# A change to a kernel

A Trainium2 kernel in raw Bass for eight cores. Each change is traced through the code before it is run; then its result is given, and at the end why.

## The inputs

From the reference program:

~~~python
kernel_name = 'mk_seq_postln_d4_jaxref_r8_7d17a3'
~~~

The reference program's inputs, by name, type and shape, before any split over the cores:

~~~text
L0_attn_x: float32 [16, 256, 128]
L0_attn_Wq: float32 [128, 128]
L0_attn_bq: float32 [128]
L0_attn_Wdown: float32 [128, 32]
L0_attn_bdown: float32 [32]
L0_attn_Wup: float32 [32, 256]
L0_attn_bup: float32 [256]
L0_attn_Wout: float32 [128, 128]
L0_attn_bout: float32 [128]
L0_ffn_wg1: float32 [128, 32]
L0_ffn_bg1: float32 [32]
L0_ffn_wg2: float32 [32, 8]
L0_ffn_w_in: float32 [8, 128, 256]
L0_ffn_w_out: float32 [8, 256, 128]
L1_attn_w_down_q: float32 [64, 128]
L1_attn_w_down_kv: float32 [64, 128]
L1_attn_w_up_q: float32 [1024, 64]
L1_attn_w_up_k: float32 [1024, 64]
L1_attn_w_up_v: float32 [1024, 64]
L1_attn_w_out: float32 [128, 1024]
L1_attn_ln_scale: float32 [128]
L1_attn_ln_bias: float32 [128]
L1_ffn_g_shared: float32 [128]
L1_ffn_W1_s: float32 [2, 128, 512]
L1_ffn_b1_s: float32 [2, 512]
L1_ffn_W2_s: float32 [2, 512, 128]
L1_ffn_b2_s: float32 [2, 128]
L1_ffn_g_routed: float32 [128]
L1_ffn_W1_r: float32 [8, 128, 512]
L1_ffn_b1_r: float32 [8, 512]
L1_ffn_W2_r: float32 [8, 512, 128]
L1_ffn_b2_r: float32 [8, 128]
L1_ffn_centroids: float32 [128, 8]
L2_attn_in_proj_w: float32 [512, 128]
L2_attn_conv_w: float32 [256, 4]
L2_attn_conv_b: float32 [256]
L2_attn_x_proj_w: float32 [40, 256]
L2_attn_dt_proj_w: float32 [256, 8]
L2_attn_dt_proj_b: float32 [256]
L2_attn_A_log: float32 [256, 16]
L2_attn_D: float32 [256]
L2_attn_out_proj_w: float32 [128, 256]
L2_ffn_shared_w1: float32 [512, 128]
L2_ffn_shared_w2: float32 [128, 512]
L2_ffn_experts_w1: float32 [8, 512, 128]
L2_ffn_experts_w2: float32 [8, 128, 512]
L2_ffn_gate_w: float32 [8, 128]
L3_attn_Wq: float32 [128, 128]
L3_attn_bq: float32 [128]
L3_attn_Wk: float32 [128, 128]
L3_attn_bk: float32 [128]
L3_attn_Wv: float32 [128, 128]
L3_attn_bv: float32 [128]
L3_attn_Wo: float32 [128, 128]
L3_attn_bo: float32 [128]
L3_ffn_w_gate: float32 [352, 128]
L3_ffn_w_up: float32 [352, 128]
L3_ffn_w_down: float32 [128, 352]
~~~

## The kernel

This version passes the check below. Parts that the changes do not touch are left out, as marked.

~~~python
from collections import namedtuple
from contextlib import ExitStack
import concourse.bass as bass
from concourse import mybir
F32, F32R, BF16 = mybir.dt.float32, mybir.dt.float32r, mybir.dt.bfloat16
ALU = mybir.AluOpType
ACT = mybir.ActivationFunctionType
AX = mybir.AxisListType
P = 128
NCORES = 8
SEQS, T, D = 16, 256, 128
S = SEQS // NCORES
NTOK = S * T
KC = T // P
NTILE = NTOK // P
# ... lines 16 to 21 left out
class Room(ExitStack):
# ... lines 23 to 25 left out
    def __call__(self, name, shape, dt=F32):
        return self.enter_context(self.nc.sbuf_tensor(f"{self.tag}_{name}", shape, dt, side=self.side))
class Chain:
    def __init__(self, eng, sem):
        self.eng, self.sem, self.k = eng, sem, 0
    def __call__(self, ins):
        self.k += 1
        ins.then_inc(self.sem, 1)
# ... lines 34 to 38 left out
class Tail:
# ... lines 40 to 42 left out
        self.cols = slice(s * T, (s + 1) * T)
        def sem(name):
            return prog.semaphore(f"{room.tag}_{name}{s}")
# ... lines 46 to 70 left out
    def act(self, act):
        act.wait_ge(self.xt_ps, 1)
        act.activation(self.prog.XH[:, self.cols], self.turn_ps, ACT.Copy).then_inc(self.xh_kept, 1)
# ... lines 74 to 120 left out
class Program:
    def __init__(self, nc, ins, out):
        self.nc, self.ins, self.out = nc, ins, out
        self.group_sems = []
    def build(self):
        nc = self.nc
        with ExitStack() as c:
# ... lines 128 to 130 left out
            self.idF = c.enter_context(nc.sbuf_tensor("idF", [P, P], F32))
# ... lines 132 to 202 left out
    def norm_stats(self, link, y, st, mv, ve, n, eps):
        v = self.nc.vector
        for t in range(n):
            ins = v.bn_stats(st[:, t, :], y[:, t, :])
# ... lines 207 to 209 left out
        for t in range(n):
            ins = v.bn_aggr(mv[:, t, :], st[:, t, :])
# ... lines 212 to 214 left out
    def load_x(self, first):
# ... lines 216 to 220 left out
        def sync(sp):
            sp.dma_start(xt_in, I["xt"]).then_inc(xt_loaded, 16)
            first.sync(sp)
            sp.dma_start(self.idF[:], I["ident"]).then_inc(self.ident_loaded, 16)
# ... lines 225 to 231 left out
        def scalar(act):
            first.scalar(act, 0)
            act.wait_ge(xt_loaded, 16)
            act.activation(self.XH[:], xt_in, ACT.Copy).then_inc(self.x_high, 1)
# ... lines 236 to 242 left out
    def head_attention(self, sb):
        nc, I, ps = self.nc, self.ins, self.ps
        H, DH, DL = 16, 8, 32
        SCALE = 1.0 / float(DH) ** 0.5
        def sem(name):
            return self.semaphore("a0_" + name)
# ... lines 249 to 267 left out
        def setup_scalar(act, part):
            if part == 0:
                act.dma_start(w_in[:], I["a0_w"]).then_inc(w_loaded, 16)
            else:
                act.wait_ge(up_loaded, 16)
                act.activation(uh[:], up_in[:], ACT.Copy).then_inc(up_high, 1)
# ... lines 274 to 283 left out
        def main(load):
# ... lines 285 to 292 left out
            bA, bB, bC, bD = ([ps[4 * s + n] for s in range(S)] for n in range(4))
# ... lines 294 to 318 left out
            def gpsimd(pool, ahead):
                load.gpsimd(pool)
                for s in range(S):
                    for k in range(2):
                        pool.wait_ge(products[s], k + 1)
                        pool.tensor_tensor(qkv[s][:, k, :], rope_t[s][:, 2 * k, :], rope_t[s][:, 2 * k + 1, :],
                                           ALU.add).then_inc(qk_done[s], 1)
# ... lines 326 to 334 left out
            def scalar(act, ahead):
                load.scalar(act)
                act.wait_ge(tables_loaded, TABLES)
                for s in range(S):
                    act.wait_ge(lat_ps[s], 1)
                    act.activation(lat_h[s][:], bB[s][0:DL, 0:T], ACT.Identity, bias=vec[0:DL, 2:3]).then_inc(lat_half[s], 1)
                for s in range(S):
                    for t in range(KC):
# ... lines 343 to 346 left out
                        act.activation(key_view(n), tok[n][:, D:2 * D].rearrange("p (g d) -> p g d", g=H),
                                       ACT.Copy).then_inc(tok_kept, 1)
                for s in range(S):
                    act.wait_ge(v_ps[s], 1)
                    act.activation(qkv[s][:, 2, :], bB[s][:, T:2 * T], ACT.Identity, bias=vec[:, 5:6]).then_inc(v_done[s], 1)
                ahead(act, slice(0, 1))
                for n in SHIFTED:
                    act.wait_ge(shifted, at(SHIFTED, n))
                    act.activation(pe_[:, n, :, :], s_[:, n, :, :], ACT.Exp, scale=SCALE).then_inc(exp_done, 1)
                    if n == SHIFTED[-2]:
                        ahead(act, slice(1, None))
                for s in range(S):
                    act.wait_ge(ont_ps[s], 1)
                    act.activation(ot[s][:], bB[s][:, 0:T], ACT.Copy).then_inc(ont_kept[s], 1)
                for s in range(S):
                    tail[s].act(act)
            def tensor(pe, ahead):
# ... lines 364 to 369 left out
                def latents():
# ... lines 371 to 379 left out
                    for s in range(S):
                        nc.tensor.matmul(bB[s][0:DL, 0:T], down_h, x_parts(s)[1], start=False, stop=True).then_inc(lat_ps[s], 1)
# ... lines 382 to 384 left out
                def raised(s, r, out):
                    cols = slice(r * D, (r + 1) * D)
                    return mm3(nc, out, uh[:, cols], ul[:, cols], lat_h[s][:], lat_l[s][:])
                def keys(s):
                    pe.wait_ge(lat_split[s], 1)
                    raised(s, 0, bC[s][:, 0:T])
                    raised(s, 1, bC[s][:, T:2 * T]).then_inc(k_ps[s], 1)
# ... lines 392 to 447 left out
                for s in range(S):
                    raised(s, 2, bB[s][:, T:2 * T]).then_inc(v_ps[s], 1)
# ... lines 450 to 464 left out
            def vector(dve, ahead):
# ... lines 466 to 470 left out
                for s in range(S):
                    dve.wait_ge(lat_half[s], 1)
                    v.scalar_tensor_tensor(lat_l[s][:], bB[s][0:DL, 0:T], vec[0:DL, 2:3], lat_h[s][:].bitcast(F32),
                                           ALU.add, ALU.subtract).then_inc(lat_split[s], 1)
                def rope(s, k):
# ... lines 476 to 479 left out
                    v.scalar_tensor_tensor(rope_t[s][:, 2 * k + 1, :], bank[s][:, T:2 * T], vec[:, 3 * k + 1:3 * k + 2],
                                           sin, ALU.add, ALU.mult).then_inc(products[s], 1)
# ... lines 482 to 507 left out
                def pv_products(n):
                    dve.wait_ge(exp_done, at(SHIFTED, n))
                    v.tensor_reduce(den[:, n, :], pe_[:, n, :, :], AX.X, ALU.add).then_inc(dchain, 1)
# ... lines 511 to 517 left out
                    else:
# ... lines 519 to 521 left out
                        v.tensor_reduce(out_view(n), prod[:, n, :].rearrange("p (h d g) -> p h d g", h=H, d=DH), AX.X,
                                        ALU.add).then_inc(dchain, 1)
# ... lines 524 to 561 left out
    def mixture(self, sb, router, act_fn, n_shared, ht, rms=False, biases=False, turned=True,
                high_by="scalar"):
        nc, I, ps, tag = self.nc, self.ins, self.ps, sb.tag
        NR = 8
# ... lines 566 to 568 left out
        NB = NTOK
# ... lines 570 to 576 left out
        GK = 32
# ... lines 578 to 580 left out
        def sem(name):
            return self.semaphore(f"{tag}_{name}")
        wr_in, wrh, wrl = sb("wr_in", [P, R]), sb("wrh", [P, R], F32R), sb("wrl", [P, R], F32R)
        rank = sb("rank", [P, NR])
        sel = sb("sel", [2 * GK, NR * P], F32R)
# ... lines 586 to 608 left out
        def setup_scalar(act):
            for e in range(EARLY):
                act.wait_ge(first_loaded[e], 16)
                act.activation(w_h[:, e, :], w_in[:, e, :], ACT.Copy).then_inc(first_high, 1)
# ... lines 613 to 615 left out
            act.activation(wrh[:], wr_in[:], ACT.Copy).then_inc(wr_high, 1)
# ... lines 617 to 622 left out
        def setup_gpsimd(pool):
            pool.dma_start(sel[:], I[f"{tag}_sel"]).then_inc(sel_loaded, 16)
# ... lines 625 to 638 left out
        def main():
# ... lines 640 to 646 left out
            if rms:
                st, mv, ve, rs, xn = (sb("st", [P, NTILE, 6]), sb("mv", [P, NTILE, 2]), sb("ve", [P, NTILE]),
                                      sb("rs", [P, NTILE]), sb("xn", [P, NTILE, D]))
                RH, RL = sb("RH", [P, 2, NB], F32R), sb("RL", [P, 2, NB], F32R)
# ... lines 651 to 688 left out
            def gpsimd(pool, ahead):
# ... lines 690 to 693 left out
                if rms:
                    pool.wait_ge(sse, 1)
                    pool.tensor_tensor(rs[:], ve[:], self.mhalf[:, 0:NTILE], ALU.pow).then_inc(rrs, 1)
                for e in range(NE):
# ... lines 698 to 700 left out
                    if acc_count(r) > 1 and 0 <= r < NR - 1:
                        pool.wait_ge(o_read, r + 1)
                        pool.wait_ge(acc_done, acc_count(r) - 1)
                        pool.tensor_tensor(acc[:], acc[:], tmp[:, r % 2, :], ALU.add).then_inc(acc_done, 1)
# ... lines 705 to 709 left out
            def scalar(act, ahead):
                def split(e):
# ... lines 712 to 715 left out
                    act.activation(w_h[:, e % WR, :], w_in[:, e % RAW, :], ACT.Copy).then_inc(w_high, 1)
# ... lines 717 to 719 left out
                def score():
                    act.wait_ge(shifted, 1)
                    act.activation(te[:], ta[:], ACT.Sigmoid if router == "sigmoid" else ACT.Exp).then_inc(exp_done, 1)
                if router != "mlp":
                    score()
                if rms:
                    act.wait_ge(rnt_ps, 1)
                    for g in range(2):
                        act.activation(RH[:, g, :], ps[bG][:], ACT.Copy, scale=gains[:, g:g + 1]).then_inc(rh_done, 1)
                for k in range(NU):
# ... lines 730 to 737 left out
                    if rounded_by_scalar(k):
# ... lines 739 to 741 left out
                        act.activation(hh[:, k % HR, :], hidden, ACT.Copy).then_inc(h_high_act, 1)
                    if k == GT:
                        act.wait_ge(gt_ps, 1)
                        act.activation(gst[:], ps[bR][0:2 * GK, :], ACT.Copy).then_inc(gt_high, 1)
                    for r in range(NR):
                        if gate_at(r) == k:
# ... lines 748 to 750 left out
                            act.activation(gsb[:, r % GB, :], ps[bG][:], ACT.Copy).then_inc(gbc_kept, 1)
# ... lines 752 to 754 left out
                    if n_shared and k == n_shared * ht + LAG - 1:
# ... lines 756 to 759 left out
                        act.activation(acc[:], ps[bO[0]][:], ACT.Copy).then_inc(acc_done, 1)
# ... lines 761 to 763 left out
            def tensor(pe, ahead):
# ... lines 765 to 795 left out
                def gate(r):
# ... lines 797 to 802 left out
                    nc.tensor.matmul(ps[bG][:], sel[:, r * P:(r + 1) * P], gst[:], start=True, stop=True).then_inc(gbc_ps, 1)
# ... lines 804 to 853 left out
                def turn_out(s, src, stop):
                    for t in range(KC):
                        cols = slice(s * T + t * P, s * T + (t + 1) * P)
# ... lines 857 to 869 left out
            def vector(dve, ahead):
# ... lines 871 to 916 left out
                def gated(r):
# ... lines 918 to 923 left out
                    if r == NR - 1:
                        for s in range(S):
                            cols = slice(s * T, (s + 1) * T)
                            v.tensor_tensor(out[:, cols], src[:, cols], gsb[:, r % GB, cols], ALU.mult).then_inc(last_gated, 1)
# ... lines 928 to 940 left out
                if rms:
                    link(self.norm_stats(link, self.X, st, mv, ve[:], NTILE, 1.1920929e-07))
                    link(v.tensor_tensor(st[:, :, 0], mv[:, :, 0], mv[:, :, 0], ALU.mult))
                    v.tensor_tensor(ve[:], ve[:], st[:, :, 0], ALU.add).then_inc(sse, 1)
# ... lines 945 to 994 left out
    def latent_attention(self, sb):
        nc, I, ps = self.nc, self.ins, self.ps
# ... lines 997 to 1011 left out
        def sem(name):
            return self.semaphore("a1_" + name)
# ... lines 1014 to 1017 left out
        sel_in, sel = sb("sel_in", [P, 2 * P]), sb("sel", [P, 2 * P], F32R)
# ... lines 1019 to 1027 left out
        def setup_scalar(act):
            for n in range(NUP):
                act.wait_ge(up_loaded[n], 16)
                act.activation(UH[:, n, :], up_in[:, n, :], ACT.Copy).then_inc(up_high, 1)
            act.wait_ge(loaded, 80)
            act.activation(wdh[:], wd_in[:], ACT.Copy).then_inc(wd_high, 1)
# ... lines 1034 to 1047 left out
        def main():
# ... lines 1049 to 1051 left out
            RT, NP = 4, 6
# ... lines 1053 to 1108 left out
            def gpsimd(pool, ahead):
                pool.wait_ge(ve_done, 1)
                pool.tensor_tensor(rs[:], ve[:], self.mhalf[:, 0:NTILE], ALU.pow).then_inc(rs_done, 1)
                for c in range(STEPS):
                    for r in range(2) if c < NG else ():
                        m = 2 * c + r
                        pool.wait_ge(rt_done, m + 1)
                        if m >= RT:
                            pool.wait_ge((qlow_done, klow_done)[r], (m - RT) // 2 + 1)
                            if r:
                                pool.wait_ge(hi_done, m - RT + 1)
                        pool.tensor_tensor(qk[:, m % RT, :], rt[:, m % RT, 0:T], rt[:, m % RT, T:2 * T], ALU.add).then_inc(add_done, 1)
# ... lines 1121 to 1137 left out
            def scalar(act, ahead):
                for i in range(S):
                    act.wait_ge(hf_done, i + 1)
                    act.activation(hh[:, i * T:(i + 1) * T], hf[:, i * T:(i + 1) * T], ACT.Copy).then_inc(hh_done, 1)
                for i in range(S):
                    act.wait_ge(c_ps, i + 1)
                    act.activation(C[:, :, i * T:(i + 1) * T], ps[bLAT[i]][:].rearrange("p (r t) -> p r t", r=2),
                                   ACT.Copy).then_inc(ch_done, 1)
                def exp(n):
# ... lines 1147 to 1149 left out
                    act.activation(pt[:, n % NP, :], ps[bST[n % 2]][:], ACT.Exp, scale=SCALE).then_inc(exp_done, 1)
                def high(g, r):
# ... lines 1152 to 1155 left out
                    act.activation((QH, KH)[r][:, g % RQK, :], qk[:, m % RT, :], ACT.Copy).then_inc(hi_done, 1)
                def turned(w):
# ... lines 1158 to 1162 left out
                    act.activation(ot[:, j:j + 2, :], ps[bOT[w]][:].rearrange("p (j t) -> p j t", j=2),
                                   ACT.Copy).then_inc(ot_kept, 1)
                for c in range(STEPS):
# ... lines 1166 to 1174 left out
                    if batch_at(c) is not None:
# ... lines 1176 to 1179 left out
                        act.activation(nm[:, b % 2, :], ps[bM][:, 0:T], ACT.Copy).then_inc(nm_kept, 1)
                    for i, k, half in values_at(c):
                        act.wait_ge(v_ps, values_before(i, k, half) + 1)
                        if i:
                            act.wait_ge(pv_done, (half + 1) * H // 2)
                        bank = bMISC if i else bPV[k]
                        act.activation(va[:, k, half * 8:(half + 1) * 8, 0:DH], ps[bank][:].rearrange("p (h d) -> p h d", d=DH),
                                       ACT.Copy).then_inc(v_kept, 1)
# ... lines 1188 to 1202 left out
            def tensor(pe, ahead):
# ... lines 1204 to 1210 left out
                for i in range(S):
                    pe.wait_ge(hl_done, i + 1)
                    cols = slice(i * T, (i + 1) * T)
# ... lines 1214 to 1217 left out
                def project(g, r):
# ... lines 1219 to 1223 left out
                    cols, col = slice(i * T, (i + 1) * T), slice(j * P, (j + 1) * P)
# ... lines 1225 to 1229 left out
                def values(i, k, half):
                    if i:
                        pe.wait_ge(v_kept, values_before(i, k, half))
# ... lines 1233 to 1239 left out
                    t, col = slice(i * T + k * P, i * T + (k + 1) * P), slice(half * 512, (half + 1) * 512)
# ... lines 1241 to 1255 left out
                def turn_maxima(b):
                    pe.wait_ge(max_done, HPB * (b + 1))
                    for t in range(KC):
                        m = nc.tensor.transpose(ps[bM][:, t * P:(t + 1) * P], negm[:, b % 2, t, :], self.idF[:])
                    m.then_inc(nm_ps, 1)
                def scores(g):
# ... lines 1262 to 1267 left out
                    for u, rows in enumerate(HEAD_ROWS):
                        nc.tensor.matmul(ps[bST[u]][:].rearrange("p (k t) -> p k t", k=KC), sel[rows, g % 2 * P:(g % 2 + 1) * P],
                                         nm[rows, b % 2, :].unsqueeze(1).broadcast_to([P // 2, KC, T]), start=True, stop=False)
                    for k in range(KC):
                        kt, cols = slice(k * P, (k + 1) * P), slice(k * T, (k + 1) * T)
                        for kk, qq in ((KH, QH), (KL, QH), (KH, QL)):
                            last = k == KC - 1 and qq is QL
                            for u, rows in enumerate(HEAD_ROWS):
                                m = nc.tensor.matmul(ps[bST[u]][:, cols], kk[rows, j, kt], qq[rows, j, :], start=False, stop=last)
# ... lines 1277 to 1291 left out
                def turn_heads(w):
# ... lines 1293 to 1296 left out
                    elif w == LAST_TURNS[0]:
# ... lines 1298 to 1303 left out
                    for e in range(2):
                        j = 2 * w % NJ + e
                        for t in range(KC):
                            m = nc.tensor.transpose(ps[bOT[w]][:, e * T + t * P:e * T + (t + 1) * P],
                                                    o[:, t, 2 * j:2 * j + 2, :].rearrange("p h d -> p (h d)"), self.idF[:])
# ... lines 1309 to 1323 left out
                for c in range(STEPS):
# ... lines 1325 to 1347 left out
                    for i, k, half in values_at(c):
                        values(i, k, half)
# ... lines 1350 to 1364 left out
            def vector(dve, ahead):
                v = nc.vector
                link = Chain(dve, chain)
                self.norm_stats(link, self.X, st, mv, ve[:], NTILE, LN_EPS).then_inc(ve_done, 1)
                dve.wait_ge(rs_done, 1)
                for t in range(NTILE):
# ... lines 1371 to 1373 left out
                for i in range(S):
                    cols = slice(i * T, (i + 1) * T)
                    v.tensor_scalar(hf[:, cols], ps[bPRE][:, cols], ln[:, 0:1], ln[:, 1:2], ALU.mult, ALU.add).then_inc(hf_done, 1)
                for i in range(S):
                    cols = slice(i * T, (i + 1) * T)
                    dve.wait_ge(hh_done, i + 1)
                    v.tensor_tensor(hl[:, cols], hf[:, cols], hh[:, cols].bitcast(F32), ALU.subtract).then_inc(hl_done, 1)
                for i in range(S):
                    cols = slice(i * T, (i + 1) * T)
                    dve.wait_ge(ch_done, i + 1)
                    for r, rows in enumerate(LO_ROWS):
                        m = v.tensor_tensor(C[rows, r, cols], ps[bLAT[i]][rows, r * T:(r + 1) * T],
                                            C[rows, r, cols].bitcast(F32), ALU.subtract)
                    m.then_inc(cl_done, 1)
                def product(g, r):
                    m = 2 * g + r
                    dve.wait_ge(qk_ps, m + 1)
                    if m >= RT:
                        dve.wait_ge(add_done, m - RT + 1)
                    v.tensor_tensor(rt[:, m % RT, :], ps[bQK[r]][:], cs[:], ALU.mult).then_inc(rt_done, 1)
                def q_low(g):
                    dve.wait_ge(hi_done, 2 * g + 1)
                    v.tensor_tensor(QL[:, g % RQK, :], qk[:, 2 * g % RT, :], QH[:, g % RQK, :].bitcast(F32),
# ... lines 1397 to 1403 left out
                def normalise(g):
                    i, j = divmod(g, NJ)
# ... lines 1406 to 1416 left out
                def quantise(n):
                    k, part = divmod(n, PIECES)
                    def scaled(ins):
                        ins.then_inc(fw_scale, 1)
# ... lines 1421 to 1462 left out
                tail[1].dve_stats(dve, link)
                tail[1].dve_norm(dve)
                tail[1].dve_low(dve)
            return Engines(sync, gpsimd, scalar, tensor, vector)
        return setup, main
    def selective_scan(self, sb):
        nc, I, ps = self.nc, self.ins, self.ps
# ... lines 1470 to 1476 stand in the diff
        w_in, wh, wl = sb("w_in", [P, 4 * P]), sb("wh", [P, 4 * P], F32R), sb("wl", [P, 4 * P], F32R)
        xp_w, dt_w, out_w = sb("xp_w", [P, NCH, P]), sb("dt_w", [P, NCH * P]), sb("out_w", [P, NCH, D])
        sel = sb("sel", [64, 2 * NST * P], F32R)
        cw, cvec, a_log, am = sb("cw", [P, NCH, KCONV]), sb("cvec", [P, NCH, 3]), sb("a_log", [P, NCH, NST]), sb("a", [P, NCH, NST])
        w_loaded, loaded, sel_loaded, w_high = (sem("weights_loaded"), sem("constants_loaded"), sem("selectors_loaded"),
                                                sem("weights_high"))
# ... lines 1483 to 1487 left out
        def setup_scalar(act):
            act.wait_ge(w_loaded, 16)
            act.activation(wh[:], w_in[:], ACT.Copy).then_inc(w_high, 1)
        def selectors_gpsimd(pool):
            pool.dma_start(sel[:], I["m2_sel"]).then_inc(sel_loaded, 16)
# ... lines 1493 to 1496 left out
            pool.wait_ge(sel_loaded, 16)
        setup = (Engines(setup_sync, setup_gpsimd, setup_scalar, idle, idle),
                 Engines(idle, selectors_gpsimd, idle, idle, idle))
        def main():
            sz, xt, delta, dx, cv = (sb(n, [P, NCH, NB]) for n in ("sz", "xt", "delta", "dx", "cv"))
            bc, bc_hi, dbl = sb("bc", [64, NB], F32R), sb("bc_hi", [64, NB], F32R), sb("dbl", [P, NB])
# ... lines 1503 to 1508 stand in the diff
            def after_first(t):
                return t.rearrange("p (s t) -> p s t", s=S)[:, :, 1:]
            xz_ps, sz_done, conv_done, xt_done = sem("xz_ready"), sem("z_silu"), sem("conv_done"), sem("x_silu")
            dbl_ps, dt_kept, bc_kept, bc_low, dp_ps = (sem("bcdt_ready"), sem("dt_kept"), sem("bc_high"), sem("bc_low"),
                                                       sem("dt_ready"))
            ab_done, en_done, rl_done, lw_done, dx_done = (sem("abs_done"), sem("exp_done"), sem("relu_done"), sem("ln_done"),
                                                           sem("delta_ready"))
            b_ps, c_ps, c_kept = sem("b_broadcast"), sem("c_broadcast"), sem("c_kept")
# ... lines 1517 to 1522 stand in the diff
            def gpsimd(pool, ahead):
                ahead(pool)
                for q in range(NQ):
                    n = q // NCH
                    pool.wait_ge(h_done, q + 1)
                    pool.wait_ge(c_kept, n + 1)
                    if q >= RC:
                        pool.wait_ge(sum_done, q - RC + 1)
                    pool.tensor_tensor(hc[:, q % RC, :], h[:, q % RH, :], cs[:, n % 2, :], ALU.mult).then_inc(hc_done, 1)
                for s in range(S):
                    tail[s].pool(pool)
            def scalar(act, ahead):
                for k in range(NCH):
                    act.wait_ge(xz_ps, NCH + k + 1)
                    act.activation(sz[:, k, :], ps[bZ[k]][:], ACT.Silu).then_inc(sz_done, 1)
                for k in range(NCH):
                    act.wait_ge(conv_done, k + 1)
                    act.activation(xt[:, k, :], cv[:, k, :], ACT.Silu, bias=cvec[:, k, 0:1]).then_inc(xt_done, 1)
                act.wait_ge(dbl_ps, 1)
                act.activation(dbl[DT, :], ps[bDBL][DT, :], ACT.Copy).then_inc(dt_kept, 1)
# ... lines 1543 to 1548 stand in the diff
                    act.activation(ab[:, k, :], ps[bDP[k]][:], ACT.Abs, bias=cvec[:, k, 1:2]).then_inc(ab_done, 1)
                for k in range(NCH):
                    act.wait_ge(ab_done, k + 1)
                    act.activation(en[:, k, :], ab[:, k, :], ACT.Exp, scale=-1.0).then_inc(en_done, 1)
                for k in range(NCH):
                    act.activation(rl[:, k, :], ps[bDP[k]][:], ACT.Relu, bias=cvec[:, k, 1:2]).then_inc(rl_done, 1)
                for k in range(NCH):
                    act.wait_ge(en_done, k + 1)
# ... lines 1557 to 1562 stand in the diff
                        act.wait_ge(dx_done, k + 1)
                    if q >= RA:
                        act.wait_ge(h_done, q - RA + 1)
                    act.activation(after_first(dA[q % RA]), after_first(delta[:, k, :]), ACT.Exp,
                                   scale=am[:, k, n:n + 1]).then_inc(dA_done, 1)
                    if k == 0:
                        act.wait_ge(c_ps, n + 1)
# ... lines 1570 to 1575 stand in the diff
                for bank, k in ((bX[0], 0), (bX[1], 1), (bZ[0], 2), (bZ[1], 3)):
                    s = slice(k * P, (k + 1) * P)
                    mm3(nc, ps[bank][:], wh[:, s], wl[:, s], self.XH[:], self.XL[:]).then_inc(xz_ps, 1)
                ahead(pe)
                for k in range(NCH):
                    pe.wait_ge(xt_done, k + 1)
                    m = nc.tensor.matmul(ps[bDBL][:], xp_w[:, k, :], xt[:, k, :], start=(k == 0), stop=(k == NCH - 1))
                m.then_inc(dbl_ps, 1)
                pe.wait_ge(dt_kept, 1)
                for k in range(NCH):
# ... lines 1586 to 1597 stand in the diff
                                     stop=True).then_inc(c_ps, 1)
# ... lines 1599 to 1608 stand in the diff
                for s in range(S):
                    tail[s].pe_residual()
                for s in range(S):
                    pe.wait_ge(y_done, s + 1)
                    for t in range(KC):
                        for k in range(NCH):
                            m = nc.tensor.matmul(tail[s].out_ps[:, t * P:(t + 1) * P],
# ... lines 1616 to 1618 left out
                self.keep_running(ps[bB[0]], 12)
                for s in range(S):
                    tail[s].pe(pe)
                self.keep_running(ps[bB[0]], 8)
            def vector(dve, ahead):
                v = nc.vector
                link = Chain(dve, chain)
                for k in range(NCH):
# ... lines 1627 to 1629 left out
                    for back in range(1, KCONV):
                        w = cw[:, k, KCONV - 1 - back:KCONV - back]
                        m = v.scalar_tensor_tensor(dst[:, :, back:], src[:, :, 0:T - back], w, dst[:, :, back:], ALU.mult, ALU.add)
# ... lines 1633 to 1636 left out
                dve.wait_ge(bc_kept, 1)
                v.tensor_tensor(bc[32:64, :], ps[bDBL][32:64, :], bc_hi[32:64, :].bitcast(F32), ALU.subtract).then_inc(bc_low, 1)
                for k in range(NCH):
                    dve.wait_ge(en_done, k + 1)
                    v.tensor_scalar(one[:, k, :], en[:, k, :], 1.0, 1.0, ALU.add, ALU.subtract).then_inc(one_done, 1)
                for k in range(NCH):
                    dve.wait_ge(rl_done, k + 1)
                    v.tensor_tensor(rl[:, k, :], rl[:, k, :], en[:, k, :], ALU.add).then_inc(sp_step, 1)
# ... lines 1645 to 1648 left out
                for k in range(NCH):
                    dve.wait_ge(lw_done, k + 1)
                    dve.wait_ge(sp_step, NCH + k + 1)
                    v.tensor_tensor(delta[:, k, :], rl[:, k, :], lw[:, k, :], ALU.add).then_inc(delta_done, 1)
                for k in range(NCH):
                    dve.wait_ge(delta_done, k + 1)
                    v.tensor_tensor(dx[:, k, :], delta[:, k, :], xt[:, k, :], ALU.mult).then_inc(dx_done, 1)
                    if k == 0:
                        dve.wait_ge(rl_done, NCH)
                        for bank in dA:
                            v.memset(bank[:, 0:NB:T], 0.0)
                        dve.wait_ge(a_exp, 1)
                        v.tensor_scalar(am[:], am[:], -1.0, None, ALU.mult).then_inc(a_neg, 1)
                def inputs(q):
# ... lines 1663 to 1681 stand in the diff
                    for k in range(NCH):
                        m = v.scalar_tensor_tensor(y[:, k, cols], xt[:, k, cols], cvec[:, k, 2:3], ps[bY[k]][:, cols],
                                                   ALU.mult, ALU.add)
                    link(m)
                    v.tensor_tensor(y[:, :, cols], y[:, :, cols], sz[:, :, cols], ALU.mult).then_inc(y_done, 1)
                for s in range(S):
                    tail[s].dve_stats(dve, link)
# ... lines 1689 to 1694 left out
    def window_attention(self, sb):
        nc, I, ps = self.nc, self.ins, self.ps
# ... lines 1697 to 1700 left out
        def sem(name):
            return self.semaphore("a3_" + name)
# ... lines 1703 to 1716 left out
        def setup_scalar(act):
            act.wait_ge(w_loaded, 16)
            act.activation(wh[:], w_in[:], ACT.Copy).then_inc(w_high, 1)
# ... lines 1720 to 1726 left out
        def main():
# ... lines 1728 to 1731 left out
            bA, bB, bC, bD = [ps[0], ps[4]], [ps[1], ps[5]], [ps[2], ps[6]], [ps[3], ps[7]]
            tail = [Tail(self, sb, s, bB[s][:, T:2 * T], None) for s in range(S)]
# ... lines 1734 to 1756 left out
            def scalar(act, ahead):
# ... lines 1758 to 1761 left out
                for s in range(S):
                    act.wait_ge(v_ps[s], 1)
                    act.activation(vp[s][:, W - 1:], bB[s][:, 0:T], ACT.Identity, bias=vec[:, 2:3]).then_inc(v_kept[s], 1)
                ahead(act)
                for s in range(S):
                    act.wait_ge(shifted[s], 1)
                    act.activation(e[s][:], e[s][:], ACT.Exp, scale=SCALE).then_inc(exp_done[s], 1)
            def tensor(pe, ahead):
# ... lines 1770 to 1773 left out
                for s in range(S):
                    xh, xl = self.XH[:, s * T:(s + 1) * T], self.XL[:, s * T:(s + 1) * T]
                    mm3(nc, bB[s][:, 0:T], wh[:, 2 * D:], wl[:, 2 * D:], xh, xl).then_inc(v_ps[s], 1)
                for s in range(S):
                    pe.wait_ge(prod_done[s], 1)
                    nc.tensor.matmul(bC[s][:], heads[:], prod[s][:, 0:2, :].rearrange("p j t -> p (j t)"), start=True, stop=True)
# ... lines 1780 to 1783 left out
                for s in range(S):
                    pe.wait_ge(den_done[s], 1)
                    for t in range(KC):
                        mm = nc.tensor.matmul(bD[s][:, t * H:(t + 1) * H], den[s][:, t * P:(t + 1) * P], self.idF[:, 0:P:DH],
                                              start=True, stop=True)
                    mm.then_inc(dent_ps[s], 1)
                for s in range(S):
                    pe.wait_ge(rec_done[s], 1)
                    for t in range(KC):
                        mm = nc.tensor.matmul(bD[s][:, T + t * P:T + (t + 1) * P],
                                              recw[s][:, t, :, :].rearrange("p h d -> p (h d)"), self.idF[:],
# ... lines 1795 to 1799 left out
                for s in range(S):
                    pe.wait_ge(on_done[s], 1)
                    for t in range(KC):
                        mm = nc.tensor.matmul(bB[s][:, T + t * P:T + (t + 1) * P], on[s][:, t * P:(t + 1) * P], wo[:],
                                              start=False, stop=(t == KC - 1))
                    mm.then_inc(tail[s].y_ps, 1)
            def vector(dve, ahead):
# ... lines 1807 to 1812 left out
                for s in range(S):
                    dve.wait_ge(s_ps[s], 1)
                    v.memset(bC[s][:, T:T + 1], PAST)
                    link(v.memset(bA[s][:, 0:2], PAST))
                    link(v.tensor_reduce(m[s][:], bC[s][:].rearrange("p (j t) -> p t j", j=2), AX.X, ALU.max))
                    link(v.tensor_tensor(m[s][:], m[s][:], bA[s][:, 0:T], ALU.max))
                    v.tensor_tensor(e[s][:, 0:2, :], bC[s][:].rearrange("p (j t) -> p j t", j=2),
                                    m[s][:].unsqueeze(1).broadcast_to([P, 2, T]), ALU.subtract)
                    v.tensor_tensor(e[s][:, 2, :], bA[s][:, 0:T], m[s][:], ALU.subtract).then_inc(shifted[s], 1)
                for s in range(S):
                    dve.wait_ge(exp_done[s], 1)
                    v.tensor_reduce(den[s][:], e[s][:].rearrange("p j t -> p t j"), AX.X, ALU.add).then_inc(den_done[s], 1)
# ... lines 1825 to 1832 left out
                for s in range(S):
                    dve.wait_ge(pv0_done[s], 1)
                    dve.wait_ge(pv_done[s], 1)
                    v.tensor_reduce(o[s][:], pv[s][:].rearrange("p j t -> p t j"), AX.X, ALU.add).then_inc(o_done[s], 1)
# ... lines 1837 to 1847 left out
    def fp4_mlp(self, sb):
        nc, I, ps = self.nc, self.ins, self.ps
        NCH = WIDE // P
# ... lines 1851 to 1853 left out
        def sem(name):
            return self.semaphore("f3_" + name)
# ... lines 1856 to 1858 left out
        def turn_weights():
            turned, kept = sem("weightsT_ready"), sem("weightsT_kept")
            banks = ps[7], ps[3], ps[7]
            def scalar(act):
                for k, (dst, bank) in enumerate(zip((wg[:], wu[:], wd[:].rearrange("p c d -> p (c d)")), banks)):
                    act.wait_ge(turned, k + 1)
                    act.activation(dst, bank[:, 0:NIP], ACT.Copy).then_inc(kept, 1)
            def tensor(pe):
                for k, bank in enumerate(banks):
                    if bank in banks[:k]:
                        pe.wait_ge(kept, banks.index(bank) + 1)
                    for j in range(NCH):
                        m = nc.tensor.transpose(bank[:, j * P:(j + 1) * P],
                                                self.wq[:, (k * NCH + j) * P:(k * NCH + j + 1) * P], self.idF[:])
                    m.then_inc(turned, 1)
                pe.wait_ge(kept, 2)
            return Engines(idle, idle, scalar, tensor, idle)
        def main():
# ... lines 1877 to 1885 left out
            xqt_ps, xqt_kept, gu_ps, silu_done, h_done = (both(sem, "xqT_ready"), both(sem, "xqT_kept"), both(sem, "gate_up_ready"),
                                                         both(sem, "silu_done"), both(sem, "h_done"))
# ... lines 1888 to 1906 left out
            def scalar(act, ahead):
                for s in range(S):
                    fp4[s].act_sign(act, self.X[:, s * KC:(s + 1) * KC, :].rearrange("p c d -> p (c d)"), NX, sign_done[s])
                def input_turned(s):
                    act.wait_ge(xqt_ps[s], 1)
                    act.activation(xqt[s][:], bank[s][0][:, 0:T], ACT.Copy).then_inc(xqt_kept[s], 1)
# ... lines 1913 to 1921 left out
                for s in range(S):
                    act.wait_ge(ss_done[s], 1)
                    act.wait_ge(h_done[s], 1)
                    fp4[s].act_sign(act, h[s][:], NH, sign_done[s])
                for s in range(S):
                    act.wait_ge(hqt_ps[s], 1)
                    act.activation(hqt[s][:, 0:2, :], bank[s][0][:].rearrange("p (c t) -> p c t", c=2), ACT.Copy)
                    act.activation(hqt[s][:, 2, :], bank[s][1][:, 0:T], ACT.Copy).then_inc(hqt_kept[s], 1)
            def tensor(pe, ahead):
# ... lines 1931 to 1948 left out
                for s in range(S):
                    pe.wait_ge(h_done[s], 1)
# ... lines 1951 to 1964 left out
            def vector(dve, ahead):
                v = nc.vector
                link = Chain(dve, chain)
                def scaled(s, n):
                    def done(ins):
                        ins.then_inc(scale_done[s], 1)
# ... lines 1971 to 1982 left out
                for s in range(S):
# ... lines 1984 to 1986 left out
                    m.then_inc(h_done[s], 1)
                for s in range(S):
                    dve.wait_ge(h_done[s], 1)
# ... lines 1990 to 2003 left out
def layout_weights(inp):
# ... lines 2005 to 2034 left out
    for tag, shared in (("f0", 0), ("f1", 2), ("f2", 1)):
        a[tag + "_rank"] = np.broadcast_to(np.arange(8, 0, -1).astype(np.float32), (P, 8))
        sel = np.zeros((2, 32, 8, P), np.float32)
# ... lines 2038 to 2064 left out
    sel = np.zeros((P, 2, P), np.float32)
# ... lines 2066 to 2076 left out
    sel = np.zeros((64, 32, P), np.float32)
    for n in range(32):
        sel[n, n] = sel[32 + n, n] = 1
# ... lines 2080 to 2093 left out
def kernel(**inputs):
# ... lines 2095 to 2101 left out
    ins = {k[3:]: nc.dram_tensor(k, v.shape, mybir.dt.from_np(v.dtype), kind="ExternalInput").ap()
# ... lines 2103 to 2107 left out
~~~

## The check

Each version is built for the chip and then run in the instruction-level simulator with its race detector on. The run must end, and the outputs must be finite and agree with the reference within bounds. A version can fail by a data race, a semaphore race, a deadlock, NaN or inf, wrong values, a read of memory that it has not written, or a refusal by the build. The simulator fills memory that was never written with NaN and refuses most reads of bytes that still belong to an earlier tile. The race detector takes semaphore waits and drains, with what follows from them, as order. Queue order serves between TensorE's matmuls and transposes, except in the row-tile case below; on another engine it does not order a compute instruction's write after an earlier compute instruction's read, whatever the distance. It also counts as data races, when nothing orders them, two engines on one PSUM bank and 32-partition quadrant, reads included; two matmuls from different row tiles of one tiling mode into one bank and quadrant; and two Pool instructions in which different Q7 cores both read or both write the same 16 partitions, the cores being counted from each operand's start partition. A wait on an engine's compute instruction covers its earlier compute instructions. Most reads of SBUF or PSUM bytes last written under another tensor's name are refused, padding included.

## Change 1, to the kernel above

~~~diff
--- before.py
+++ after.py
@@ -1470,7 +1470,8 @@
         NST, KCONV, NCH = 16, 4, 2
         NB = NTOK
         NQ = NST * NCH
-        RA, RD, RH, RC = 2, 3, 4, 3
+        RA, RD, RH, RC, RT = 2, 3, 4, 3, 2
+        BY_VECTOR = (0, 1, 4, 7, 10, 13)
         DT = slice(64, 96)
         def sem(name):
             return self.semaphore("m2_" + name)
@@ -1503,6 +1504,8 @@
             ab, en, rl, one, lw = (sb(n, [P, NCH, NB]) for n in ("abs", "en", "relu", "one", "log"))
             dbu, h, hc, cs = (sb(n, [P, k, NB]) for n, k in (("dbu", RD), ("h", RH), ("hc", RC), ("cs", 2)))
             y = sb("gated", [P, NCH, NB])
+            dxt, bt = sb("dx_turned", [P, NTILE, NCH * P]), sb("b_turned", [P, NTILE, NST])
+            turned = sb("input_turned", [P, RT, NTILE, NCH * P])
             bX, bZ, bDBL, bDP, bB, bC, bY = (4, 7), (5, 6), 0, (4, 7), (0, 1), (2, 3), (5, 6)
             tail = [Tail(self, sb, s, ps[bank][:, 0:T], ps[bank][:, T:2 * T]) for s, bank in zip(range(S), (7, 4))]
             dA = [ps[bank][:] for bank in bDP]
@@ -1517,6 +1520,14 @@
             dA_done, dbu_done, h_done, hc_done, sum_done = (sem("decay_ready"), sem("input_ready"), sem("state_ready"),
                                                            sem("readout_ready"), sem("readout_summed"))
             one_done, sp_step, delta_done = sem("one_plus_exp"), sem("softplus_step"), sem("softplus_done")
+            bt_ps, bt_kept, dxt_ps, dxt_kept = sem("bT_ready"), sem("bT_kept"), sem("dxT_ready"), sem("dxT_kept")
+            turned_done, input_ps = sem("turned_input_ready"), sem("input_back")
+            def vector_steps(n):
+                return sum(m in BY_VECTOR for m in range(n))
+            def scalar_steps(n):
+                return n - vector_steps(n)
+            def bank_users(b, n):
+                return [m for m in range(n) if m not in BY_VECTOR or m % 2 == b]
             y_done, chain, a_exp, a_neg = sem("gated_ready"), sem("dve_chain"), sem("a_exp"), sem("a_negated")
             def sync(sp, ahead):
                 ahead(sp)
@@ -1543,6 +1554,8 @@
                 act.activation(bc[0:32, :], ps[bDBL][0:32, :], ACT.Copy)
                 act.activation(bc_hi[32:64, :], ps[bDBL][32:64, :], ACT.Copy).then_inc(bc_kept, 1)
                 act.activation(am[:, 0, :], a_log[:, 0, :], ACT.Exp)
+                act.wait_ge(bt_ps, 1)
+                act.activation(bt[:], ps[bC[1]][:, 0:NTILE * NST].rearrange("p (t n) -> p t n", t=NTILE), ACT.Copy).then_inc(bt_kept, 1)
                 ahead(act)
                 for k in range(NCH):
                     act.wait_ge(dp_ps, k + 1)
@@ -1557,6 +1570,14 @@
                     act.activation(lw[:, k, :], en[:, k, :], ACT.Ln, bias=1.0).then_inc(lw_done, 1)
                 act.activation(am[:, 1, :], a_log[:, 1, :], ACT.Exp).then_inc(a_exp, 1)
                 act.wait_ge(a_neg, 1)
+                def turned_inputs(n, tiles):
+                    m = scalar_steps(n)
+                    if m >= RT:
+                        act.wait_ge(input_ps, NCH * (m - RT + 1))
+                    for t in tiles:
+                        ins = act.activation(turned[:, m % RT, t, :], dxt[:, t, :], ACT.Copy, scale=bt[:, t, n:n + 1])
+                    if tiles[-1] == NTILE - 1:
+                        ins.then_inc(turned_done, 1)
                 for q in range(NQ):
                     n, k = divmod(q, NCH)
                     if q < NCH:
@@ -1570,6 +1591,15 @@
                         if n >= 2:
                             act.wait_ge(hc_done, 2 * n - 2)
                         act.activation(cs[:, n % 2, :], ps[bC[n % 2]][:], ACT.Copy).then_inc(c_kept, 1)
+                    if q < NCH:
+                        act.wait_ge(dxt_ps, k + 1)
+                        act.activation(dxt[:, k * KC:(k + 1) * KC, :], ps[bY[k]][:].rearrange("p (t d) -> p t d", t=KC),
+                                       ACT.Copy).then_inc(dxt_kept, 1)
+                        if k == NCH - 1:
+                            act.wait_ge(dxt_kept, NCH)
+                            turned_inputs(2, range(NTILE))
+                    if n >= 1 and n + 2 < NST and n + 2 not in BY_VECTOR:
+                        turned_inputs(n + 2, range(k * KC, (k + 1) * KC))
                 for s in range(S):
                     tail[s].act(act)
             def tensor(pe, ahead):
@@ -1586,12 +1616,32 @@
                     nc.tensor.matmul(ps[bDP[k]][:], dt_w[DT, k * P:(k + 1) * P], dbl[DT, :], start=True,
                                      stop=True).then_inc(dp_ps, 1)
                 pe.wait_ge(bc_low, 1)
+                for t in range(NTILE):
+                    m = nc.tensor.matmul(ps[bC[1]][:, t * NST:(t + 1) * NST], bc[:, t * P:(t + 1) * P], sel[:, 0:NST * P:P],
+                                         start=True, stop=True)
+                m.then_inc(bt_ps, 1)
+                def bank_free(b, n):
+                    users = bank_users(b, n)
+                    if users and users[-1] in BY_VECTOR:
+                        pe.wait_ge(dbu_done, NCH * (vector_steps(users[-1]) + 1))
+                    elif users:
+                        pe.wait_ge(h_done, NCH * users[-1] + b + 1)
+                def turn_back(n, k):
+                    m = scalar_steps(n)
+                    if k == 0:
+                        pe.wait_ge(turned_done, m + 1)
+                    bank_free(k, n)
+                    for t in range(NTILE):
+                        ins = nc.tensor.transpose(ps[bB[k]][:, t * P:(t + 1) * P], turned[:, m % RT, t, k * P:(k + 1) * P], self.idF[:])
+                    ins.then_inc(input_ps, 1)
                 def broadcast(n):
-                    if n >= 2:
-                        pe.wait_ge(dbu_done, 2 * n - 2)
-                    elif n == 1:
-                        pe.wait_ge(bc_kept, 1)
-                    nc.tensor.matmul(ps[bB[n % 2]][:], sel[:, n * P:(n + 1) * P], bc[:], start=True, stop=True).then_inc(b_ps, 1)
+                    if n in BY_VECTOR:
+                        if n == 0:
+                            pe.wait_ge(bc_kept, 1)
+                        bank_free(n % 2, n)
+                        nc.tensor.matmul(ps[bB[n % 2]][:], sel[:, n * P:(n + 1) * P], bc[:], start=True, stop=True).then_inc(b_ps, 1)
+                    if n == 1:
+                        pe.wait_ge(bt_kept, 1)
                     if n >= 2:
                         pe.wait_ge(c_kept, n - 1)
                     nc.tensor.matmul(ps[bC[n % 2]][:], sel[:, (NST + n) * P:(NST + n + 1) * P], bc[:], start=True,
@@ -1599,10 +1649,21 @@
                 broadcast(0)
                 broadcast(1)
                 pe.wait_ge(sz_done, NCH)
+                for half in range(NCH):
+                    for k in range(NCH):
+                        pe.wait_ge(dx_done, k + 1)
+                        for t in range(KC):
+                            cols = slice((half * KC + t) * P, (half * KC + t + 1) * P)
+                            m = nc.tensor.transpose(ps[bY[half]][:, (t * NCH + k) * P:(t * NCH + k + 1) * P], dx[:, k, cols], self.idF[:])
+                    m.then_inc(dxt_ps, 1)
                 for q in range(NQ):
                     n, k = divmod(q, NCH)
                     if k == 0 and n + 2 < NST:
                         broadcast(n + 2)
+                    if n + 1 < NST and n + 1 not in BY_VECTOR:
+                        turn_back(n + 1, k)
+                    if q < NCH:
+                        pe.wait_ge(dxt_kept, k + 1)
                     pe.wait_ge(hc_done, q + 1)
                     nc.tensor.matmul(ps[bY[k]][:], self.idF[:], hc[:, q % RC, :], start=(n == 0),
                                      stop=(n == NST - 1)).then_inc(sum_done, 1)
@@ -1663,19 +1724,23 @@
                     n, k = divmod(q, NCH)
                     if q < NCH:
                         dve.wait_ge(dx_done, k + 1)
-                    dve.wait_ge(b_ps, n + 1)
+                    dve.wait_ge(b_ps, vector_steps(n) + 1)
                     if q >= RD:
                         dve.wait_ge(h_done, q - RD + 1)
                     v.tensor_tensor(dbu[:, q % RD, :], dx[:, k, :], ps[bB[n % 2]][:], ALU.mult).then_inc(dbu_done, 1)
                 inputs(0)
                 for q in range(NQ):
-                    if q + 1 < NQ:
+                    n, k = divmod(q, NCH)
+                    if q + 1 < NQ and (q + 1) // NCH in BY_VECTOR:
                         inputs(q + 1)
-                    dve.wait_ge(dbu_done, q + 1)
+                    if n in BY_VECTOR:
+                        dve.wait_ge(dbu_done, NCH * vector_steps(n) + k + 1)
+                    else:
+                        dve.wait_ge(input_ps, NCH * scalar_steps(n) + k + 1)
                     dve.wait_ge(dA_done, q + 1)
                     if q >= RH:
                         dve.wait_ge(hc_done, q - RH + 1)
-                    v.tensor_tensor_scan(h[:, q % RH, :], dA[q % RA], dbu[:, q % RD, :], 0.0, ALU.mult, ALU.add).then_inc(h_done, 1)
+                    v.tensor_tensor_scan(h[:, q % RH, :], dA[q % RA], dbu[:, q % RD, :] if n in BY_VECTOR else ps[bB[k]][:], 0.0, ALU.mult, ALU.add).then_inc(h_done, 1)
                 dve.wait_ge(sum_done, NQ)
                 for s in range(S):
                     cols = slice(s * T, (s + 1) * T)
~~~

### Trace

**1. Hunks, in order.**
- Constants: adds RT=2 and BY_VECTOR=(0,1,4,7,10,13).
- Buffers: SBUF dxt [128,4,256], bt [128,4,16], turned [128,2,4,256].
- Semaphores bt_ps, bt_kept, dxt_ps, dxt_kept, turned_done, input_ps; helpers vector_steps, scalar_steps, bank_users.
- Scalar: copies bank 3 to bt; adds turned_inputs; the loop copies banks 5 and 6 to dxt and fills turned.
- TensorE: bt matmuls into bank 3; bank_free, turn_back into banks 0 and 1; broadcast sends B only for BY_VECTOR steps; transposes of dx into banks 5 and 6; loop calls turn_back and waits on dxt_kept.
- Vector: dbu only for BY_VECTOR steps; the other scans read `ps[bB[k]][:]`.

**2. bt.** `sel[:, 0:NST*P:P]` has 64 rows and 16 columns, one per B row, high and low halves summed. `bc[:, t*P:(t+1)*P]` gives 128 tokens out, so bank 3 takes 4 × 16 columns. `pe.wait_ge(bc_low, 1)` stands before it, so both halves of bc are written, bc_low following bc_kept on Vector. Could broadcast(1) overwrite bank 3 before the Scalar copy? `if n == 1: pe.wait_ge(bt_kept, 1)` closes that. The Scalar wait on bt_ps needs only bc_low, which needs bc_kept from earlier Scalar instructions, so there is no cycle.

**3. dx transposes.** Banks 5 and 6 held z; `pe.wait_ge(sz_done, NCH)` orders the Silu reads before the transposes. For half 0, t = 0, 1 and k = 0, 1 the columns (t*2+k)*128 run 0, 128, 256, 384: one full bank. The Scalar view `(t d)`, t=2, gives d = 256, channel chunk k at k*128. dx_done reaches 2 once Vector has a_exp, which Scalar increments before its `a_neg` wait; no cycle. Bank 5 is then reused for y at q=0, after `pe.wait_ge(dxt_kept, 1)`; bank 6 at q=1 after 2. dxt is read by turned_inputs after `act.wait_ge(dxt_kept, NCH)`.

**4. turned ring.** turned_inputs(2) uses m = scalar_steps(2) = 0, slot 0. Step 3: m = 1, slot 1. Step 5: m = 5-3 = 2, slot 0, with the wait input_ps ≥ 2*(2-2+1) = 2, which is both turn_backs of step 2. The slot's reads are therefore done. turned_done rises only on the last tile, and turn_back waits m+1 at k=0. The count agrees.

**5. Vector counts.** inputs(q) waits b_ps ≥ vector_steps(n)+1: n=0 gives 1, n=1 gives 2, n=4 gives 3, matching the broadcasts in BY_VECTOR. Scan q=4 (n=2) waits input_ps ≥ 2*0+1 = 1; q=5 waits 2; q=6 (n=3, scalar_steps(3)=1) waits 3; q=7 waits 4.

**6. Scan operands.** Is the new second tensor legal? `dA = [ps[bank][:] for bank in bDP]` is PSUM banks 4 and 7, and the new operand is bank 0 or 1, also PSUM. The Trainium skill's PSUM page states that a VectorE instruction may take at most one tensor input from PSUM, and that with two the second is read as zeros with no error reported. This would give a wrong state from step 2 on. Whether the builder refuses it does not show in the printed lines; the page describes a silent fault.

**7. bank_free, run by hand along the TensorE queue.**
- broadcast(0), broadcast(1): users of bank 0 before 0 and of bank 1 before 1 are empty. No wait.
- q=0: broadcast(2) sends only C after c_kept ≥ 1; no turn_back, since 1 is in BY_VECTOR. hc_done 1 arrives through scan 0.
- q=1: no broadcast; hc_done 2.
- q=2 (n=1,k=0): broadcast(3) sends C after c_kept ≥ 2. Then turn_back(2,0): turned_done ≥ 1, users of bank 0 below 2 are [0], wait dbu_done ≥ 2*(0+1) = 2. Met. input_ps = 1.
- q=3: turn_back(2,1): users of bank 1 are [1], dbu_done ≥ 4, met by inputs(3). input_ps = 2.
- q=4 (n=2,k=0): the loop's first call is `broadcast(n + 2)` = broadcast(4). Step 4 is in BY_VECTOR, so bank_free(0, 4) runs. bank_users(0, 4) takes m=0 (even), drops m=1 (odd, by Vector), takes m=2 and m=3: [0, 2, 3]. The last is 3, not in BY_VECTOR, so the wait is `pe.wait_ge(h_done, NCH * users[-1] + b + 1)` = h_done ≥ 7.

**8. Can h_done reach 7 there?** The seventh scan is q=6, n=3, k=0. It waits input_ps ≥ 3. The third input_ps increment is the last transpose of turn_back(3, 0). The call `turn_back(n + 1, k)` with n+1 = 3, k = 0 stands at q=4 as well, but after `broadcast(n + 2)`. TensorE's sequencer is held at the h_done wait, so that transpose is never issued. input_ps stays at 2, scan 6 never starts, and h_done stops at 6.

**9. Any other incrementer?** h_done is incremented only by the scan, input_ps only by turn_back, and both run in program order on their own engine. turn_back(3,0) itself would wait for turned_done ≥ 2 and h_done ≥ 5, which are available; its place behind broadcast(4) is the trouble. The old wait, `dbu_done, 2 * n - 2`, asked at q=4 for dbu_done ≥ 6, made by inputs(5), with no need of later TensorE work. The new bank sharing (a scalar step uses both banks) asks for a step whose input TensorE has not yet sent.

**10. Remaining places.** The same shape recurs: broadcast(7) at n=5 would wait for step 6 on bank 1, before turn_back(6). The tail is unchanged in the printed lines.

**11. Weighing.** Two faults stand. The double PSUM input is a silent value fault on the chip, or a refusal if the builder tests it. The cycle is certain on every schedule: TensorE at q=4 waits for scan 6, and scan 6 waits for a transpose behind that wait. The run never reaches a compared output, so a deadlock is the forecast, with a build refusal over the scan operands as the lesser possibility.

Verdict before the run: it deadlocks (chance of passing: 3 in 100).

### Result

The version was refused by the build.

~~~text
AssertionError: tensor_tensor_scan: data0 and data1 cannot both be in PSUM
  line 160, in build: self.run(m2(), f2_setup)
  line 191, in run: @block.vector
  line 193, in _: main.vector(dve, ahead("vector"))
  line 1743, in vector: v.tensor_tensor_scan(h[:, q % RH, :], dA[q % RA], dbu[:, q % RD, :] if n in BY_VECTOR else ps[bB[k]][:], 0.0, ALU.mult, ALU.add).then_inc(h_done, 1)
~~~

## Trying a fix

Step 6 holds: in `tensor_tensor_scan` at line 1743, data0 is `dA[q % RA]` in bank 4 or 7 and data1 is `ps[bB[k]][:]`. One needs SBUF; `cv`, dead after the Silu, takes the decay. Steps 7 to 10's deadlock is mended too, with `inputs(14)`, which would block scan 13.

~~~diff
--- before.py
+++ after.py
@@ -1509,5 +1509,5 @@
             bX, bZ, bDBL, bDP, bB, bC, bY = (4, 7), (5, 6), 0, (4, 7), (0, 1), (2, 3), (5, 6)
             tail = [Tail(self, sb, s, ps[bank][:, 0:T], ps[bank][:, T:2 * T]) for s, bank in zip(range(S), (7, 4))]
-            dA = [ps[bank][:] for bank in bDP]
+            dA = [cv[:, r, :] for r in range(RA)]
             def after_first(t):
                 return t.rearrange("p (s t) -> p s t", s=S)[:, :, 1:]
@@ -1659,8 +1659,8 @@
                 for q in range(NQ):
                     n, k = divmod(q, NCH)
-                    if k == 0 and n + 2 < NST:
-                        broadcast(n + 2)
                     if n + 1 < NST and n + 1 not in BY_VECTOR:
                         turn_back(n + 1, k)
+                    if k == NCH - 1 and n + 2 < NST:
+                        broadcast(n + 2)
                     if q < NCH:
                         pe.wait_ge(dxt_kept, k + 1)
@@ -1732,6 +1732,4 @@
                 for q in range(NQ):
                     n, k = divmod(q, NCH)
-                    if q + 1 < NQ and (q + 1) // NCH in BY_VECTOR:
-                        inputs(q + 1)
                     if n in BY_VECTOR:
                         dve.wait_ge(dbu_done, NCH * vector_steps(n) + k + 1)
@@ -1742,4 +1740,6 @@
                         dve.wait_ge(hc_done, q - RH + 1)
                     v.tensor_tensor_scan(h[:, q % RH, :], dA[q % RA], dbu[:, q % RD, :] if n in BY_VECTOR else ps[bB[k]][:], 0.0, ALU.mult, ALU.add).then_inc(h_done, 1)
+                    if q + 1 < NQ and (q + 1) // NCH in BY_VECTOR:
+                        inputs(q + 1)
                 dve.wait_ge(sum_done, NQ)
                 for s in range(S):
~~~

Each scan now has at most one PSUM input, and no space is added. Vector's `rl_done` wait covers the Silu reads of `cv` before the memset. `turn_back(6, 1)` precedes `broadcast(7)`, and scan 13 precedes `inputs(14)`, so the wait for `h_done` 14 can be met. Later `C` broadcasts still come a step before their use. The main risk is a left-out use of `cv` or a race never reached before. Chance of passing: 84 in 100.

The patched version passed the check.

The run confirms that the build accepts the scan with the decay in `cv` and that the patched order ends without a deadlock; it was not run on a chip. The patch cures the fault. That `cv` is free after the Silu was partly a guess at left-out lines. It gives up decay in PSUM and forming `dbu` ahead of the preceding scan, at every Vector step, though only steps 7 and 13 need that. No hunk was tested alone.

## Why change 1 failed

The deciding rule is a limit on operands: the two tensor inputs of a scan may not both lie in PSUM. The build's own assertion states it for this instruction, and the Trainium skill's PSUM page gives the general form for VectorE. Before the change the second input was always `dbu`, an SBUF buffer, and that protected the decay operand in its PSUM bank.

On a chip. The build refuses this version, so no program exists and nothing reaches a chip.

The trace in hindsight. Step 6 found both operands in PSUM and cited the right rule, then closed with "Whether the builder refuses it does not show in the printed lines; the page describes a silent fault." A refusal by the build is one of the listed ways to fail, and the scan is constructed while the program is built.

Step 11 then put the cycle first: "The run never reaches a compared output". That leaves the refusal as "the lesser possibility", although a refusal precedes any run.

The cycle of steps 7 to 9 recounts correctly, but no run tested it. In the patched version `broadcast(4)` comes at q = 5, after both calls of `turn_back(3, k)`, and still waits for h_done ≥ 7, which scan 6 can now supply. Step 10 named the wait of `broadcast(7)` for step 6 on bank 1, but not its second half: on Vector, `inputs(14)` stood before scan 13 and waited for that broadcast, while the broadcast waited for scan 13. Moving the TensorE call alone would have left this cycle.

To carry over. When a change moves one input of a VectorE instruction into PSUM, check where its other tensor input lives on every branch of a conditional operand. Rank a broken operand rule ahead of a deadlock or wrong values, because the build can refuse it before anything runs.
